# Prologue and first-phase rebalancing: first x load, the split between PE-turned and DVE-turned base tiles, gather schedule, and the order of the base hi/lo split

A Trainium2 kernel in raw Bass, reviewed for correctness before it was run.

## The reference

~~~python
import numpy as np
import jax
import jax.numpy as jnp
def _softmax(x, axis=-1):
    return jax.nn.softmax(x, axis=axis)
def _gelu(x):
    return jax.nn.gelu(x, approximate=True)
def _silu(x):
    return jax.nn.silu(x)
def _sigmoid(x):
    return jax.nn.sigmoid(x)
def _layernorm(x, axis=-1, eps=1e-05):
    m = jnp.mean(x, axis=axis, keepdims=True)
    v = jnp.var(x, axis=axis, keepdims=True)
    return (x - m) / jnp.sqrt(v + eps)
def _scatter_add(tgt, idx, src, axis=0):
    return tgt.at[idx].add(src)
def _segment_sum(src, seg, n):
    return jax.ops.segment_sum(src, seg, n)
kernel_name = 'mk_adaln_ffn_d2_seqx_r4_25aa64'
def setup_inputs(seed: int=0):
    np.random.seed(seed)
    _w = jnp.asarray
    def _rec_inputs():
        import jax
        import jax.numpy as jnp
        _rk = jax.random.key(seed)
        x = -7.109e-05 + 0.9999 * jax.random.normal(jax.random.fold_in(_rk, 1), (32, 64, 1024), jnp.float32)
        _lenS = 64 - jax.random.randint(jax.random.fold_in(_rk, 7), (32,), 0, max(1, 64 // 4) + 1, jnp.int32)
        _lenS2 = 64 - jax.random.randint(jax.random.fold_in(_rk, 8), (32,), 0, max(1, 64 // 4) + 1, jnp.int32)
        itok_B_0_15 = jax.random.randint(jax.random.fold_in(_rk, 11), (32,), 0, 16, jnp.int32)
        return (x, itok_B_0_15)
    x, itok_B_0_15 = _rec_inputs()
    def _L0_cond_setup():
        import jax, jax.numpy as jnp
        import numpy as np
        MAX_LORAS = 16
        IN, OUT = (1024, 1024)
        B, S = (8, 512)
        key = jax.random.key(seed)
        k1, k2, k3 = jax.random.split(key, 3)
        x = jax.random.normal(k1, (B, S, IN), dtype=jnp.float32)
        adapter_ids = jax.random.randint(k2, (B,), 0, MAX_LORAS)
        weight = jax.random.normal(k3, (MAX_LORAS, OUT, IN), dtype=jnp.float32) * 0.02
        return {'x': x, 'adapter_ids': adapter_ids, 'weight': weight}
    _L0_cond_all = _L0_cond_setup()
    _L0_cond_in = {k: v for k, v in _L0_cond_all.items() if k in ('weight',)}
    del _L0_cond_all
    def _L0_ffn_setup():
        import jax, jax.numpy as jnp
        import numpy as np
        B, S, D, O, E, R = (2, 1024, 1024, 1024, 8, 16)
        TOP_K = 2
        SCALING = 32.0 / 16.0
        key = jax.random.key(seed)
        k = jax.random.split(key, 6)
        x = jax.random.normal(k[0], (B, S, D), dtype=jnp.float32)
        W_base = jax.random.normal(k[1], (O, D), dtype=jnp.float32) * 0.02
        b_base = jax.random.normal(k[2], (O,), dtype=jnp.float32) * 0.02
        W_router = jax.random.normal(k[3], (E, D), dtype=jnp.float32) * 0.01
        lora_A = jax.random.normal(k[4], (E, R, D), dtype=jnp.float32) * (1.0 / np.sqrt(D))
        lora_B = jax.random.normal(k[5], (E, O, R), dtype=jnp.float32) * 0.02
        return {'x': x, 'W_base': W_base, 'b_base': b_base, 'W_router': W_router, 'lora_A': lora_A, 'lora_B': lora_B}
    _L0_ffn_all = _L0_ffn_setup()
    _L0_ffn_in = {k: v for k, v in _L0_ffn_all.items() if k in ('W_base', 'b_base', 'W_router', 'lora_A', 'lora_B')}
    del _L0_ffn_all
    def _L1_cond_setup():
        import jax, jax.numpy as jnp
        import numpy as np
        B, C, T = (64, 64, 1024)
        S, D = (16, 64)
        key = jax.random.key(seed)
        k1, k2, k3 = jax.random.split(key, 3)
        x = jax.random.normal(k1, (B, C, T), dtype=jnp.float32)
        condition = jax.random.randint(k2, (B,), 0, S, dtype=jnp.int64)
        bound = float(np.sqrt(6.0 / C))
        weights = jax.random.uniform(k3, (S, C, D), dtype=jnp.float32, minval=-bound, maxval=bound)
        return {'x': x, 'condition': condition, 'weights': weights}
    _L1_cond_all = _L1_cond_setup()
    _L1_cond_in = {k: v for k, v in _L1_cond_all.items() if k in ('weights',)}
    del _L1_cond_all
    def _L1_ffn_setup():
        import jax, jax.numpy as jnp
        import numpy as np
        B, L, H, Dh, M = (4, 512, 16, 64, 256)
        D = H * Dh
        key = jax.random.key(seed)
        kx, ku, kd, kp = jax.random.split(key, 4)
        x = jax.random.normal(kx, (B, L, D), dtype=jnp.float32)
        up = jax.random.normal(ku, (H, Dh, M), dtype=jnp.float32)
        down = jax.random.normal(kd, (H, M, Dh), dtype=jnp.float32)
        perm = jax.random.permutation(kp, D)
        return {'x': x, 'up': up, 'down': down, 'perm': perm}
    _L1_ffn_all = _L1_ffn_setup()
    _L1_ffn_in = {k: v for k, v in _L1_ffn_all.items() if k in ('up', 'down', 'perm')}
    del _L1_ffn_all
    return {'x': x, 'itok_B_0_15': itok_B_0_15, 'L0_cond_weight': _L0_cond_in['weight'], 'L0_ffn_W_base': _L0_ffn_in['W_base'], 'L0_ffn_b_base': _L0_ffn_in['b_base'], 'L0_ffn_W_router': _L0_ffn_in['W_router'], 'L0_ffn_lora_A': _L0_ffn_in['lora_A'], 'L0_ffn_lora_B': _L0_ffn_in['lora_B'], 'L1_cond_weights': _L1_cond_in['weights'], 'L1_ffn_up': _L1_ffn_in['up'], 'L1_ffn_down': _L1_ffn_in['down'], 'L1_ffn_perm': _L1_ffn_in['perm']}
def reference(x, itok_B_0_15, L0_cond_weight, L0_ffn_W_base, L0_ffn_b_base, L0_ffn_W_router, L0_ffn_lora_A, L0_ffn_lora_B, L1_cond_weights, L1_ffn_up, L1_ffn_down, L1_ffn_perm):
    import jax
    import jax.numpy as jnp
    def _L0_cond_ref(x, adapter_ids, weight):
        import jax, jax.numpy as jnp
        import numpy as np
        MAX_LORAS = 16
        IN, OUT = (1024, 1024)
        B, S = (8, 512)
        w = weight[adapter_ids]
        return jnp.einsum('bsi,boi->bso', x, w)
    def _L0_ffn_ref(x, W_base, b_base, W_router, lora_A, lora_B):
        import jax, jax.numpy as jnp
        import numpy as np
        B, S, D, O, E, R = (2, 1024, 1024, 1024, 8, 16)
        TOP_K = 2
        SCALING = 32.0 / 16.0
        d = x.shape[-1]
        n_experts = W_router.shape[0]
        xf = x.reshape(-1, d)
        logits = xf @ W_router.T
        probs = jax.nn.softmax(logits, axis=-1)
        topk_p, topk_i = jax.lax.top_k(probs, TOP_K)
        topk_p = topk_p / jnp.sum(topk_p, axis=-1, keepdims=True)
        w = jnp.sum(jax.nn.one_hot(topk_i, n_experts, dtype=xf.dtype) * topk_p[..., None], axis=1)
        h = jnp.einsum('td,erd->ter', xf, lora_A)
        lora_out = jnp.einsum('ter,eor,te->to', h, lora_B, w) * SCALING
        base = x @ W_base.T + b_base
        return base + lora_out.reshape(x.shape[:-1] + (W_base.shape[0],))
    def _L1_cond_ref(x, condition, weights):
        import jax, jax.numpy as jnp
        import numpy as np
        B, C, T = (64, 64, 1024)
        S, D = (16, 64)
        W = weights[condition]
        return jnp.einsum('bct,bcd->bdt', x, W)
    def _L1_ffn_ref(x, up, down, perm):
        import jax, jax.numpy as jnp
        import numpy as np
        B, L, H, Dh, M = (4, 512, 16, 64, 256)
        D = H * Dh
        b, l, Dm = x.shape
        h, d = (up.shape[0], up.shape[1])
        unperm = jnp.argsort(perm)
        t = x.reshape(b * l, Dm)
        t = t[:, perm]
        t = t.reshape(b * l, h, d)
        t = jnp.einsum('bhd,hdm->bhm', t, up)
        t = jax.nn.gelu(t, approximate=False)
        t = jnp.einsum('bhm,hmd->bhd', t, down)
        t = t.reshape(b * l, h * d)
        t = t[:, unperm]
        out = t.reshape(b, l, Dm)
        return out
    x = x + _L0_ffn_ref(_L0_cond_ref(x, itok_B_0_15, L0_cond_weight), L0_ffn_W_base, L0_ffn_b_base, L0_ffn_W_router, L0_ffn_lora_A, L0_ffn_lora_B)
    x = x + _L1_ffn_ref(_L1_cond_ref(x, itok_B_0_15, L1_cond_weights), L1_ffn_up, L1_ffn_down, L1_ffn_perm)
    return x
_drawn_inputs = setup_inputs
def setup_inputs(seed=0):
    import zlib
    import numpy as np
    out = dict(_drawn_inputs(seed))
    spreads = {}
    factors = {'L0_ffn_b_base': 2.933}
    for name, (base, spread) in spreads.items():
        noise = np.random.default_rng([zlib.crc32(name.encode()), seed]).standard_normal(out[name].shape)
        drawn = base * np.exp(spread * noise) if base else spread * noise
        out[name] = jnp.asarray(drawn.astype(out[name].dtype))
    for name, factor in factors.items():
        out[name] = (out[name] * factor).astype(out[name].dtype)
    return out
~~~

## The kernel before

This version passed the check below.

Parts that the change does not touch are left out, as marked.

~~~python
from contextlib import ExitStack
import concourse.bass as bass
from concourse import mybir
F32 = mybir.dt.float32
F32R = mybir.dt.float32r
I32 = mybir.dt.int32
ALU = mybir.AluOpType
ACT = mybir.ActivationFunctionType
AX_X = mybir.AxisListType.X
P = 128
SEQS, TOK, D = 32, 64, 1024
IDS = 16
EXPERTS, RANK = 8, 16
HEADS, HD, HIDDEN = 16, 64, 256
ER = EXPERTS * RANK
AR = ER + EXPERTS
KT = D // P
SQ = 32
PAIRS = SEQS // 2
GSEQ = 8
GP = GSEQ // 2
GROUPS = SEQS // GSEQ
GT = GSEQ * TOK
STEPS = KT
LAST = GROUPS * STEPS
XBUF = 4
HALF = D // 2
BIG = -3.0e38
SEQ_BITS = 5
CS = KT // 2
SPLIT_ORDER = (0, 1, 2, 3, 5, 6, 7)
C_SLOT = 13
SOON = 5
BUSY = 8
BATCHED = PAIRS - 4
TILE_PIECES = (range(0, 6), range(6, 11), range(11, 16))
GATHERS = range(PAIRS // 4, PAIRS // 4 + KT)
def build(nc, xT, x_seq, ids, adapters, w_base, b_base, lora_a_router, lora_b, mix, up, down, perm, out):
    ctx = ExitStack()
    with ctx:
        def sem(name):
            return ctx.enter_context(nc.semaphore(name))
        start = (nc.sbuf_base + P - 1) // P * P
        used = [0]
        def region(kib):
            used[0] += int(kib * 1024)
# ... lines 47 to 50 left out
        ring = at(weights_at, "ring", [P, KT, 2, D])
        base_t = at(weights_at, "base_t", [P, KT, 2, KT, P], F32R)
        c_at = region(64)
        c_all = at(c_at, "c_all", [P, KT, SEQS * TOK])
# ... lines 55 to 129 left out
        wide = [ctx.enter_context(nc.psum_tensor(f"wide{i}", [P, 2, GT], F32)) for i in range(2)]
        bank4 = ctx.enter_context(nc.psum_tensor("bank4", [P, GT], F32))
        y_wide = ctx.enter_context(nc.psum_tensor("y_wide", [P, 2, GT], F32))
        bank7 = ctx.enter_context(nc.psum_tensor("bank7", [P, GT], F32))
# ... lines 134 to 146 left out
        ids_in, sort_ids_in, perm_in, ar_in, b_in, bias_in, mix_in, up_in = (
            sem(n) for n in ("ids_in", "sort_ids_in", "perm_in", "ar_in", "b_in", "bias_in", "mix_in", "up_in"))
        base_in = [sem(f"base_in{j}") for j in range(KT)]
        x_in_in = [sem(f"x_in_in{i}") for i in range(2)]
        slot_in = [[sem(f"slot_in{z}_{k}") for k in range(KT)] for z in range(2)]
        xres_in = [sem(f"xres_in{i}") for i in range(XBUF)]
        stored = sem("stored")
        down_in = [sem(f"down_in{i}") for i in range(2)]
        waited = sem("waited")
        mix_ready, mix_begun, down_begun, half_kept, x1_first_ok, up_last_in = (
            sem(n) for n in ("mix_ready", "mix_begun", "down_begun", "half_kept", "x1_first_ok", "up_last_in"))
        ident_ok, consts, number_ok, sorting, placed_ok, sorted_done, order_ok = (
            sem(n) for n in ("ident_ok", "consts", "number_ok", "sorting", "placed_ok", "sorted_done", "order_ok"))
        base_four_ok = sem("base_four_ok")
        loads_ok, lists_ok, tile_in, tile_turned, hw_turned_ok, hw_placed = (
            sem(n) for n in ("loads_ok", "lists_ok", "tile_in", "tile_turned", "hw_turned_ok", "hw_placed"))
        rows_ok, row_in_step, row_out_step = (sem(n) for n in ("rows_ok", "row_in_step", "row_out_step"))
        b_tr, b_hi_ok, b_ok, base_tr, base_turned, base_hi_ok, base_ok = (
            sem(n) for n in ("b_tr", "b_hi_ok", "b_ok", "base_tr", "base_turned", "base_hi_ok", "base_ok"))
        block_done, c_tok_ok, turn_done, c_pair_ok, c_kept, last_kept = (
            sem(n) for n in ("block_done", "c_tok_ok", "turn_done", "c_pair_ok", "c_kept", "last_kept"))
        router_done, gap_ok, tanh_ok, chain, hw_ok, hw_tr_done, hw_t_ok = (
            sem(n) for n in ("router_done", "gap_ok", "tanh_ok", "chain", "hw_ok", "hw_tr_done", "hw_t_ok"))
        part_used, c_hi_ok, c_lo_ok, hw_hi_ok, hw_lo_ok, up_hi_ok, up_ok = (
            sem(n) for n in ("part_used", "c_hi_ok", "c_lo_ok", "hw_hi_ok", "hw_lo_ok", "up_hi_ok", "up_ok"))
        c_done, x1_ok, tr_done, x1_tok_ok, y_done, y_hi_ok, y_ok = (
            sem(n) for n in ("c_done", "x1_ok", "tr_done", "x1_tok_ok", "y_done", "y_hi_ok", "y_ok"))
        u_done, act_ok, d_done, fin_ok = (sem(n) for n in ("u_done", "act_ok", "d_done", "fin_ok"))
        x_rows = xT.rearrange("d (g t) -> (d g) t", t=GT)
        out_rows = out.rearrange("d (g t) -> (d g) t", t=GT)
        bias_rows = b_base.rearrange("(d a) -> d a", a=1)
        def over_steps(eng, step, first=2):
# ... lines 179 to 183 left out
            for j in range(first, STEPS):
                step(GROUPS - 1, j)
        def last_seqs(eng):
            return [eng.value_load(order[0:1, 2, (z + 1) * PAIRS - 1:(z + 1) * PAIRS], min_val=0, max_val=SEQS - 1)
                    for z in range(2)]
# ... lines 189 to 214 left out
        def hw_slot(g):
            return bass.ds((g % 2) * GT, GT)
        block = ctx.enter_context(nc.Block(no_gpsimd_drain=True))
        @block.sync
        def _(sp):
            sp.dma_start(perm_sb[:, :], perm).then_inc(perm_in, 16)
            sp.dma_start(my_id[:, :], ids.rearrange("(s a) -> s a", a=1)).then_inc(sort_ids_in, 16)
            sp.dma_start(ids_sb[:, :], ids.rearrange("(a s) -> a s", a=1)).then_inc(ids_in, 16)
            sp.wait_ge(lists_ok, 1)
            def of_order(row, t, z, most):
                return sp.value_load(order[0:1, row, bass.ds(t + z * PAIRS, 1)], min_val=0, max_val=most)
            def first_pair():
                first = of_order(1, 0, 0, IDS - 1)
                for k in range(KT):
                    sp.dma_start(ring[:, k, 0, :], adapters[bass.ds(first, 1), k * P:(k + 1) * P, :]
                                 .rearrange("a p o -> p (a o)")).then_inc(slot_in[0][k], 16)
            def load_pair(t):
                which = [of_order(1, t, z, IDS - 1) for z in range(2)]
                changed = [of_order(3, t, z, 1) for z in range(2)]
                def rows(z, k):
                    sp.dma_start(ring[:, k, z, :], adapters[bass.ds(which[z], 1), k * P:(k + 1) * P, :]
                                 .rearrange("a p o -> p (a o)")).then_inc(slot_in[z][k], 16)
                def rows_of(lists):
# ... lines 238 to 271 left out
            def load_mix(g, p):
                which = [sp.value_load(ids_sb[0:1, bass.ds(g * GSEQ + 2 * p + z, 1)], min_val=0, max_val=IDS - 1)
                         for z in range(2)]
                for z in range(2):
                    sp.dma_start(mix_sb[z * TOK:(z + 1) * TOK, bass.ds(g % 2, 1), p, :],
                                 mix[bass.ds(which[z], 1), :, :].rearrange("a c d -> c a d")).then_inc(mix_in, 16)
            sp.wait_ge(ids_in, 16)
            for p in range(GP):
# ... lines 280 to 306 left out
        def _(pool):
            def on_its_own():
                pool.sem_inc(waited, 1)
            def gather(dst, table, rows, signal):
                pool.indirect_dma_start(dst, None, table, bass.IndirectOffsetOnAxis(ap=rows, axis=0)) \
                    .then_inc(signal, 16)
            def next_row(rows, stepped, j, n):
                pool.tensor_scalar(rows[:, j:j + 1], rows[:, j:j + 1], 1, None, ALU.add).then_inc(stepped, 1)
                pool.wait_ge(stepped, n + 1)
                on_its_own()
            pool.iota(spots[:, 0:2 * SEQS], pattern=[[0, 2], [1, SEQS]], base=0, channel_multiplier=0,
# ... lines 318 to 322 left out
            pool.iota(my_number[:, :], pattern=[[0, 1]], base=0, channel_multiplier=1,
                      allow_small_or_imprecise_dtypes=True).then_inc(number_ok, 1)
            pool.memset(ones[:, :], 1.0).then_inc(number_ok, 1)
            pool.memset(ident[:, :], 0.0).then_inc(ident_ok, 1)
            pool.wait_ge(ident_ok, 1)
            pool.affine_select(out=ident[:, :], in_=ident[:, :], compare_op=ALU.not_equal, fill=1.0, base=0,
                               pattern=[[-1, P]], channel_multiplier=1).then_inc(ident_ok, 1)
            pool.iota(ahead[:, :], pattern=[[-1, EXPERTS]], base=EXPERTS, channel_multiplier=0,
                      allow_small_or_imprecise_dtypes=True).then_inc(consts, 1)
            pool.sem_inc(c_kept, 2)
            pool.wait_ge(perm_in, 16)
            def gather_base(j):
                gather(base_rows[:, j, :, :].rearrange("p k o -> p (k o)"), w_base, perm_sb[:, j:j + 1], base_in[j])
            for j in range(SOON):
                gather_base(j)
            def keep_pair(t):
                seqs = [pool.value_load(order[0:1, 2, bass.ds(t + z * PAIRS, 1)], min_val=0, max_val=SEQS - 1)
                        for z in range(2)]
                pool.wait_ge(c_pair_ok, t * 2 + 2)
                on_its_own()
                for z in range(2):
                    pool.tensor_copy(c_all[:, :, bass.ds(seqs[z] * TOK, TOK)], c_pair[:, :, z * TOK:(z + 1) * TOK]) \
                        .then_inc(c_kept, 1)
            pool.wait_ge(order_ok, 1)
            for t in range(PAIRS - 1):
                keep_pair(t)
                if t % 4 == 0 and t // 4 < KT - SOON:
                    j = t // 4 + SOON
                    if t > 0:
                        pool.wait_ge(tile_turned, t // 4)
                    gather(raw_tile[:, :], w_base, perm_sb[:, j:j + 1], tile_in)
                if t in GATHERS:
                    j = t - GATHERS[0]
                    gather(b_rows[:, j, :], lora_b, perm_sb[:, j:j + 1], b_in)
                    gather(bias[:, j:j + 1], bias_rows, perm_sb[:, j:j + 1], bias_in)
            pool.wait_ge(base_hi_ok, 5)
            on_its_own()
            pool.tensor_tensor(base_t[:, 4, 1, :, :], base_rows[:, 4, :, :], base_t[:, 4, 0, :, :].bitcast(F32),
                               ALU.subtract).then_inc(base_four_ok, 1)
            pool.wait_ge(rows_ok, 2)
            pool.wait_ge(tile_turned, KT - SOON)
            pool.wait_ge(hw_placed, BATCHED * 2 + 8)
            for s in range(XBUF):
                next_row(row_in, row_in_step, s, s)
                gather(xres[:, s, :], x_rows, row_in[:, s:s + 1], xres_in[s])
            def store(g, j, src):
                pool.indirect_dma_start(out_rows, bass.IndirectOffsetOnAxis(ap=row_out[:, j:j + 1], axis=0),
                                        src, None).then_inc(stored, 16)
            def finish(g, j):
                b, nj = j % XBUF, (j + XBUF) % STEPS
                refills = not late(g, j, XBUF)
                for n in [j] if refills else range(j, STEPS) if late(g, j, XBUF) and j == XBUF else []:
                    next_row(row_out, row_out_step, n, g * STEPS + n)
                if refills:
                    next_row(row_in, row_in_step, nj, g * STEPS + j + XBUF)
                pool.wait_ge(fin_ok, g * STEPS + j + 1)
                if refills:
                    on_its_own()
# ... lines 381 to 385 left out
            for j in range(STEPS):
                finish(GROUPS - 1, j)
            pool.wait_ge(stored, LAST * 16)
        @block.tensor
        def _(pe):
# ... lines 391 to 397 left out
            def adapter_blocks(i, half, ks, landed):
                for k in ks:
                    if k == 0:
                        pe.wait_ge(x_in_in[half], i * 32 + 32)
                    for z in range(2):
                        pe.wait_ge(slot_in[z][k], landed[z])
# ... lines 404 to 409 left out
            def twin_blocks(ks):
                for k in ks:
                    if k == 0:
                        pe.wait_ge(x_in_in[0], 32)
                    pe.wait_ge(slot_in[0][k], 16)
                    for h in range(2):
# ... lines 416 to 431 left out
            def turn_hw(t):
                pe.wait_ge(hw_ok, t + 1)
                for z in range(2):
                    half = slice(z * ER // 2, (z + 1) * ER // 2)
# ... lines 436 to 438 left out
            def turn_base(j):
                pe.wait_ge(base_in[j], 16)
                if j >= 3:
                    pe.wait_ge(base_turned, j - 2)
                transposes(base_set(j), [base_rows[:, j, k, :] for k in range(KT)], base_tr)
            def stay_busy():
# ... lines 445 to 455 left out
            pe.matmul(sorted_ps[:, 0:4 * SEQS], ones[:, :], placed[:, :], start=True, stop=True).then_inc(sorted_done, 1)
            pe.wait_ge(ident_ok, 2)
            for j in range(SOON):
                turn_base(j)
            stay_busy()
            twin_blocks(range(KT))
            pe.wait_ge(loads_ok, 1)
            pe.wait_ge(base_turned, SOON)
            pe.wait_ge(ar_in, 16)
            landed = landings(1)
# ... lines 466 to 579 left out
            def first_step():
                pe.wait_ge(base_ok, 1)
                for part in range(CS):
                    base_leads(0, 0, part)
                pe.wait_ge(base_ok, 2)
                pe.wait_ge(hw_t_ok, (PAIRS - 1 - BATCHED) * 2)
                base_leads(0, 1, 0)
                base_leads(0, 1, 1)
                pe.wait_ge(hw_ok, PAIRS)
                pe.transpose(last_hw_ps[:, 0:P], hw[:, :], ident[:, :]).then_inc(hw_tr_done, 1)
                base_leads(0, 1, 2)
                base_leads(0, 1, 3)
# ... lines 592 to 624 left out
            def step(g, j):
                if early(g, j, 1):
                    first_step()
                    return
                if early(g, j, 2):
                    second_step()
                    return
                if early(g, j, 3):
                    third_step()
                    return
                if early(g, j, 6) and j == 5:
                    pe.wait_ge(base_ok, KT - 1)
                g1, j1 = (g, j - 1) if j >= 1 else (g - 1, STEPS - 1)
                g2, j2 = (g, j - 2) if j >= 2 else (g - 1, STEPS + j - 2)
                g3, j3 = (g, j - 3) if j >= 3 else (g - 1, STEPS + j - 3)
                for part in range(CS):
                    base(g, j, part)
                lora(g, j)
                if late(g, j, 1):
                    last_steps()
                    return
# ... lines 646 to 652 left out
        def _(act):
# ... lines 654 to 656 left out
            def out_of_acc(t, half):
                act.wait_ge(block_done, (t + 1) * KT)
                nc.scalar.copy(c_tok[:, 0:HALF], acc[half][0][:, :]).then_inc(c_tok_ok, 1)
            def turned(t):
                act.wait_ge(turn_done, 1)
                act.wait_ge(c_kept, t * 2 + 2)
                nc.scalar.copy(c_pair[:, 0:KT // 2, :], turn_ps[0][:, :].rearrange("p (k t) -> p k t", t=P)) \
                    .then_inc(c_pair_ok, 1)
            def keep_last(half, seqs):
                for z in range(2):
                    nc.scalar.copy(c_all[:, half * KT // 2:(half + 1) * KT // 2, bass.ds(seqs[z] * TOK, TOK)],
                                   turn_ps[half][:, :].rearrange("p (k z t) -> p k z t", z=2, t=TOK)[:, :, z, :]) \
                        .then_inc(last_kept, 1)
            def tanh(t):
                act.wait_ge(gap_ok, t + 1)
                nc.scalar.activation(th, gap, ACT.Tanh, scale=0.5).then_inc(tanh_ok, 1)
            def base_leading(j):
                act.wait_ge(block_done, (PAIRS - 1) * KT + j + 1)
                nc.scalar.copy(base_t[:, j, 0, :, :], base_rows[:, j, :, :]).then_inc(base_hi_ok, 1)
            def load_x(t, half):
                for z in range(2):
                    seq = act.value_load(order[0:1, 2, bass.ds(t + z * PAIRS, 1)], min_val=0, max_val=SEQS - 1)
                    act.dma_start(x_in[:, half, z, :, :],
                                  x_seq[bass.ds(seq, 1), :, :, :].rearrange("a p k t -> p (a k) t")) \
                        .then_inc(x_in_in[half], 16)
            def next_x(t, half):
                act.wait_ge(block_done, (t + 1) * KT)
                load_x(t + 2, half)
            def base_copied(j):
                act.wait_ge(base_tr, j + 1)
                for h in range(2):
                    last = nc.scalar.copy(base_rows[:, j, h * KT // 2:(h + 1) * KT // 2, :],
                                          base_set(j)[h][:, :].rearrange("p (k o) -> p k o", o=P))
                last.then_inc(base_turned, 1)
            def tile_kept(i):
                act.wait_ge(tile_turned, i + 1)
                nc.scalar.copy(base_rows[:, bass.ds(i + SOON, 1), :, :].rearrange("p a k o -> p (a k o)"), c_tok[:, :]) \
                    .then_inc(base_turned, 1)
            def hw_put(i):
                act.wait_ge(hw_turned_ok, i + 1)
                for n in range(4):
                    for z in range(2):
                        seq = act.value_load(order[0:1, 2, bass.ds(i * 4 + n + z * PAIRS, 1)], min_val=0, max_val=SEQS - 1)
                        nc.scalar.copy(hw_t[:, bass.ds(seq * TOK, TOK)], hw_lines[:, n, z * TOK:(z + 1) * TOK]) \
                            .then_inc(hw_placed, 1)
            act.sem_inc(hw_placed, 8)
            act.wait_ge(lists_ok, 1)
            load_x(0, 0)
            for j in range(SOON):
                base_copied(j)
            load_x(1, 1)
            for half in range(2):
                next_x(half, half)
                tanh(half)
            with act.Fori(0, KT - SOON) as i:
                for n in range(4):
                    next_x(i * 4 + 2 + n, n % 2)
                    tanh(i * 4 + 2 + n)
                    if n == 2:
                        tile_kept(i)
                        hw_put(i)
            for j in range(0, 5):
                base_leading(j)
            tanh(PAIRS - 2)
            for j in range(5, 7):
                base_leading(j)
            seqs = last_seqs(act)
            out_of_acc(PAIRS - 1, 1)
            act.wait_ge(b_tr, 1)
            act.wait_ge(base_four_ok, 1)
            for h in range(2):
                last = nc.scalar.copy(b_hi[:, h * KT // 2:(h + 1) * KT // 2, :],
                                      b_ps[h][:, :].rearrange("p (j o) -> p j o", o=P))
            last.then_inc(b_hi_ok, 1)
            turned(PAIRS - 1)
            keep_last(0, seqs)
            def c_leading(g, part):
                ks = slice(part * KT // CS, (part + 1) * KT // CS)
                if part > 0 and not (isinstance(g, int) and g == 0):
                    act.wait_ge(part_used, (g - 1) * CS + part + 1)
                nc.scalar.copy(c_hi_of(g, part), c_all[:, ks, bass.ds(g * GT, GT)]).then_inc(c_hi_ok, 1)
            def hw_leading(g):
                nc.scalar.copy(hw_hi[:, hw_slot(g)], hw_t[:, bass.ds(g * GT, GT)]).then_inc(hw_hi_ok, 1)
            def gelu(g, j, i):
                act.wait_ge(u_done, (g * STEPS + j) * 2 + i // 2 + 1)
                nc.scalar.activation(act_of(g, j)[:, i, :], u_ps[i][:, :], ACT.Gelu).then_inc(act_ok, 1)
            def x1_tokens(way, x1_tok, ps):
                act.wait_ge(tr_done, way + 1)
                nc.scalar.copy(x1_tok[:, :], ps[:, :]).then_inc(x1_first_ok if way == 0 else x1_tok_ok, 1)
            def up_leading(g, j):
                up_raw, up_hi, _ = up_split(g, j)
                if late(g, j, 1):
                    act.wait_ge(up_last_in, 32)
                else:
                    act.wait_ge(up_in, (g * STEPS + j) * 32 + 32)
                nc.scalar.copy(up_hi[:, :], up_raw[:, :]).then_inc(up_hi_ok, 1)
            def y_leading(g, j):
                act.wait_ge(y_done, g * STEPS + j + 1)
                nc.scalar.copy(y_split(g, j)[0][:, :].rearrange("f (p z t) -> f p z t", z=2, t=TOK), y_ps)                     .then_inc(y_hi_ok, 1)
            def mix_here(g):
                act.wait_ge(mix_in, (g + 1) * (GSEQ * 16))
                nc.scalar.copy(mix_now[:, :, :], mix_sb[:, bass.ds(g % 2, 1), :, :].rearrange("c a p d -> c (a p) d")) \
                    .then_inc(mix_ready, 1)
            def step(g, j):
                g1, j1 = (g, j - 1) if j >= 1 else (g - 1, STEPS - 1)
                if early(g, j, 1):
                    act.wait_ge(base_ok, 4)
                    act.wait_ge(c_kept, PAIRS * 2)
                    act.wait_ge(last_kept, 4)
                    for part in range(CS):
                        c_leading(g, part)
                    tanh(PAIRS - 1)
                    base_leading(7)
                    up_leading(g, j)
                    act.wait_ge(base_ok, 5)
                    act.wait_ge(hw_t_ok, (PAIRS - BATCHED) * 2)
                    hw_leading(g)
                    mix_here(g)
                    return
                if early(g, j, 2):
                    x1_tokens(0, x1_tok, tr_ps)
                    y_leading(g1, j1)
                    return
                g2, j2 = (g, j - 2) if j >= 2 else (g - 1, STEPS + j - 2)
                splits = j == STEPS - 1 and not late(g, j, 1)
                if splits:
                    for part in range(1, CS):
# ... lines 784 to 791 left out
                    y_leading(g1, j1)
                if j == 0:
                    mix_here(g)
                gelu(g2, j2, 3)
                up_leading(g1, j1)
                if late(g, j, 1):
                    up_leading(g, j)
                if j == 5 and not late(g, j, STEPS):
                    hw_leading(g + 1)
                    act.wait_ge(base_ok, KT - 1)
                    c_leading(g + 1, 0)
            over_steps(act, step)
            y_leading(GROUPS - 1, STEPS - 1)
            for i in range(4):
                gelu(GROUPS - 1, STEPS - 2, i)
            for i in range(4):
                gelu(GROUPS - 1, STEPS - 1, i)
        @block.vector
        def _(dve):
            LINKS = 13
# ... lines 812 to 843 left out
            nc.vector.tensor_scalar(order[:, 1, :], order[:, 0, :], SEQ_BITS, None, ALU.logical_shift_right) \
                .then_inc(lists_ok, 1)
            dve.wait_ge(lists_ok, 1)
            sorted_by(nc.vector.tensor_tensor(order[:, 3, 1:SEQS], order[:, 1, 1:SEQS], order[:, 1, 0:SEQS - 1],
                                              ALU.not_equal))
# ... lines 849 to 862 left out
            for rows in (row_in, row_out):
                nc.vector.tensor_scalar(rows[:, :], perm_sb[:, :], GROUPS, -1, ALU.mult, ALU.add).then_inc(rows_ok, 1)
            dve.wait_ge(consts, 1)
            def out_of_acc(t, half):
                dve.wait_ge(block_done, (t + 1) * KT)
                nc.vector.tensor_copy(c_tok[:, HALF:D], acc[half][1][:, :]).then_inc(c_tok_ok, 1)
            def turn_pair(t, half):
                dve.wait_ge(block_done, (t + 1) * KT)
# ... lines 871 to 884 left out
            def route(t, hw_out=hw[:, :]):
# ... lines 886 to 900 left out
                link(nc.vector.reduce_max(m2, rest[:, :], AX_X))
                nc.vector.tensor_tensor(gap, m1, m2, ALU.subtract).then_inc(gap_ok, 1)
                link(nc.vector.scalar_tensor_tensor(out=score[:, :], in0=rest[:, :], scalar=m2,
                                                    in1=ahead[:, :], op0=ALU.is_equal, op1=ALU.mult))
# ... lines 905 to 912 left out
                nc.vector.tensor_tensor(hw_out.rearrange("p (e r) -> p e r", r=RANK),
                                        h_l[:, 0:ER].rearrange("p (e r) -> p e r", r=RANK),
                                        mixw[:, :].rearrange("p (e a) -> p e a", a=1).broadcast_to([P, EXPERTS, RANK]),
                                        ALU.mult).then_inc(hw_ok, 1)
                assert n[0] == LINKS
            def hw_turned(t, hw_ps=hw_ps):
# ... lines 919 to 921 left out
                for z in range(2):
                    nc.vector.tensor_copy(hw_t[:, bass.ds(seqs[z] * TOK, TOK)], hw_ps[:, z * TOK:(z + 1) * TOK]) \
                        .then_inc(hw_t_ok, 1)
            def keep_last(half, seqs):
                for z in range(2):
                    nc.vector.tensor_copy(c_all[:, half * KT // 2:(half + 1) * KT // 2, bass.ds(seqs[z] * TOK, TOK)],
                                          turn_ps[half][:, :].rearrange("p (k z t) -> p k z t", z=2, t=TOK)[:, :, z, :]) \
                        .then_inc(last_kept, 1)
            def base_rest(j):
                dve.wait_ge(base_hi_ok, j + 1)
                nc.vector.tensor_tensor(base_t[:, j, 1, :, :], base_rows[:, j, :, :],
                                        base_t[:, j, 0, :, :].bitcast(F32), ALU.subtract).then_inc(base_ok, 1)
            def turn_tile(i, pieces):
                if pieces[0] == 0:
                    dve.wait_ge(tile_in, (i + 1) * 16)
                    dve.wait_ge(base_turned, i + SOON)
                for n in pieces:
                    q, r = n // 4, n % 4
                    last = nc.vector.transpose(
                        c_tok[r * SQ:(r + 1) * SQ, :].rearrange("p (k o) -> p k o", o=P)[:, :, q * SQ:(q + 1) * SQ],
                        raw_tile[q * SQ:(q + 1) * SQ, :].rearrange("p (k o) -> p k o", o=P)[:, :, r * SQ:(r + 1) * SQ])
                if pieces[-1] == 15:
                    last.then_inc(tile_turned, 1)
            def turn_four(i):
                dve.wait_ge(hw_ok, i * 4 + 4)
                dve.wait_ge(hw_placed, i * 8 + 8)
                for q in range(P // SQ):
                    for r in range(P // SQ):
                        last = nc.vector.transpose(hw_lines[q * SQ:(q + 1) * SQ, :, r * SQ:(r + 1) * SQ],
                                                   hw_four[r * SQ:(r + 1) * SQ, :, q * SQ:(q + 1) * SQ])
                last.then_inc(hw_turned_ok, 1)
            def pair(t, half):
                turn_pair(t, half)
                hw_turned(t - 1)
                route(t)
            turn_pair(0, 0)
            route(0)
            with dve.Fori(0, KT - SOON) as i:
                for n in range(4):
                    t = i * 4 + 1 + n
                    turn_pair(t, (n + 1) % 2)
                    if n < 3:
                        turn_tile(i, TILE_PIECES[n])
                    else:
                        turn_four(i)
                    route(t, hw_four[:, (n + 1) % 4, :])
            pair(PAIRS - 3, 1)
            turn_pair(PAIRS - 2, 0)
            for j in SPLIT_ORDER[0:3]:
                base_rest(j)
            seqs = last_seqs(dve)
            hw_turned(PAIRS - 3)
            route(PAIRS - 2)
            out_of_acc(PAIRS - 1, 1)
            base_rest(SPLIT_ORDER[3])
            turned(PAIRS - 1)
            keep_last(1, seqs)
            hw_turned(PAIRS - 2)
            dve.wait_ge(b_hi_ok, 1)
            for h in range(2):
                ks = slice(h * KT // 2, (h + 1) * KT // 2)
                last = nc.vector.tensor_tensor(b_lo[:, ks, :], b_ps[h][:, :].rearrange("p (j o) -> p j o", o=P),
                                               b_hi[:, ks, :].bitcast(F32), ALU.subtract)
            last.then_inc(b_ok, 1)
            dve.wait_ge(bias_in, KT * 16)
            def c_rest(g, part):
                ks = slice(part * KT // CS, (part + 1) * KT // CS)
                dve.wait_ge(c_hi_ok, g * CS + part + 1)
                nc.vector.tensor_tensor(c_lo[:, ks, bass.ds(g * GT, GT)], c_all[:, ks, bass.ds(g * GT, GT)],
                                        c_hi_of(g, part).bitcast(F32), ALU.subtract).then_inc(c_lo_ok, 1)
            def hw_rest(g):
                dve.wait_ge(hw_hi_ok, g + 1)
                nc.vector.tensor_tensor(hw_lo[:, bass.ds(g * GT, GT)], hw_t[:, bass.ds(g * GT, GT)],
                                        hw_hi[:, hw_slot(g)].bitcast(F32), ALU.subtract).then_inc(hw_lo_ok, 1)
            def layer0_out(g, j):
                b = j % XBUF
# ... lines 998 to 1001 left out
            def up_rest(g, j):
                up_raw, up_hi, up_lo = up_split(g, j)
                dve.wait_ge(up_hi_ok, g * STEPS + j + 1)
                nc.vector.tensor_tensor(up_lo[:, :], up_raw[:, :], up_hi[:, :].bitcast(F32),
                                        ALU.subtract).then_inc(up_ok, 1)
            def y_rest(g, j):
                dve.wait_ge(y_hi_ok, g * STEPS + j + 1)
                y_hi, y_lo = y_split(g, j)
                nc.vector.tensor_tensor(y_lo[:, :].rearrange("f (p z t) -> f p z t", z=2, t=TOK), y_ps,
                                        y_hi[:, :].bitcast(F32).rearrange("f (p z t) -> f p z t", z=2, t=TOK),
                                        ALU.subtract).then_inc(y_ok, 1)
            def result(g, j):
                b, n = j % XBUF, g * STEPS + j
                to = xres[:, b, :] if late(g, j, XBUF) else out_sb[:, :]
                dve.wait_ge(d_done, n + 1)
                if early(g, j, 1):
                    dve.wait_ge(base_ok, 6)
                elif not late(g, j, XBUF):
                    dve.wait_ge(stored, n * 16)
                if halved(g, j):
                    nc.vector.tensor_tensor(xres[:, b, :], half_ps[:, :], xres[:, b, :], ALU.add).then_inc(half_kept, 1)
                    dve.wait_ge(half_kept, n + 1)
                if late(g, j, 1):
                    for h, cols in enumerate(halves(g, j)):
                        dve.wait_ge(d_done, n + 1 + h)
                        last = nc.vector.tensor_tensor(xres[:, b, cols], d_bank(g, j, cols)[:, cols], xres[:, b, cols],
# ... lines 1028 to 1031 left out
            def x1_turned(g, j, x1_tok=x1_tok):
                b = j % XBUF
                dve.wait_ge(x1_ok, g * STEPS + j + 1)
                if not early(g, j, 2):
                    dve.wait_ge(y_done, g * STEPS + j)
                for q in range(P // SQ):
                    for f in range(P // SQ):
                        last = nc.vector.transpose(
                            x1_tok[q * SQ:(q + 1) * SQ, :].rearrange("p (c f) -> p c f", f=P)[:, :, f * SQ:(f + 1) * SQ],
                            xres[f * SQ:(f + 1) * SQ, b, :].rearrange("p (c q t) -> p c q t", c=GP, t=SQ)[:, :, q, :])
                last.then_inc(x1_tok_ok, 1)
            def step(g, j):
                g1, j1 = (g, j - 1) if j >= 1 else (g - 1, STEPS - 1)
                g3, j3 = (g, j - 3) if j >= 3 else (g - 1, STEPS + j - 3)
                if early(g, j, 1):
                    route(PAIRS - 1)
                    base_rest(SPLIT_ORDER[4])
                    c_rest(g, 0)
                    hw_turned(PAIRS - 1, last_hw_ps)
                    c_rest(g, 1)
                    c_rest(g, 2)
                    c_rest(g, 3)
                    hw_rest(g)
                    layer0_out(g, j)
                    return
                if j == STEPS - 1 and not late(g, j, 1):
                    c_rest(g + 1, 1)
                layer0_out(g, j)
# ... lines 1060 to 1075 left out
                    x1_turned(g, j)
                    up_rest(g1, j1)
                    return
                if not early(g, j, 3):
                    result(g3, j3)
                x1_turned(g, j)
                up_rest(g1, j1)
                y_rest(g1, j1)
                if early(g, j, 4):
                    base_rest(SPLIT_ORDER[j + 3])
                if j == 5 and not late(g, j, STEPS):
                    hw_rest(g + 1)
                    c_rest(g + 1, 0)
            over_steps(dve, step, 5)
            y_rest(GROUPS - 1, STEPS - 1)
            result(GROUPS - 1, STEPS - 3)
            result(GROUPS - 1, STEPS - 2)
            result(GROUPS - 1, STEPS - 1)
def kernel(x, itok_B_0_15, L0_cond_weight, L0_ffn_W_base, L0_ffn_b_base, L0_ffn_W_router, L0_ffn_lora_A,
           L0_ffn_lora_B, L1_cond_weights, L1_ffn_up, L1_ffn_down, L1_ffn_perm):
    import numpy as np
    import concourse.bacc as bacc
    from concourse.bass_utils import run_bass_kernel_spmd
    x, L0_cond_weight, lora_a, lora_b, router, up, down = (
# ... lines 1100 to 1116 left out
    args = [nc.dram_tensor(f"{k}_dram", a.shape, mybir.dt.from_np(a.dtype), kind="ExternalInput").ap()
            for k, a in arrays.items()]
    out = nc.dram_tensor("out_dram", (D, SEQS * TOK), F32, kind="ExternalOutput").ap()
# ... lines 1120 to 1123 left out
~~~

## The change

The change shortens the start of the kernel and takes work off GpSimd. Four base-weight tiles are turned on TensorE instead of five. The fifth goes through the VectorE 32×32 transpose before the pair loop, and its low-part subtraction moves from GpSimd to VectorE through a new `SPLIT_ORDER`. The first x load moves to the sync queue ahead of the adapters, ScalarE starts its PSUM copies without waiting for the sort, the `lora_b` and bias gathers start earlier, and `turn_four` is split over two pairs.

~~~diff
--- before.py
+++ after.py
@@ -27,15 +27,16 @@
 HALF = D // 2
 BIG = -3.0e38
 SEQ_BITS = 5
 CS = KT // 2
-SPLIT_ORDER = (0, 1, 2, 3, 5, 6, 7)
+SPLIT_ORDER = (0, 1, 2, 4, 3, 5, 6, 7)
 C_SLOT = 13
-SOON = 5
-BUSY = 8
+SOON = 4
+LOOPED = KT - SOON - 1
+BUSY = 4
 BATCHED = PAIRS - 4
 TILE_PIECES = (range(0, 6), range(6, 11), range(11, 16))
-GATHERS = range(PAIRS // 4, PAIRS // 4 + KT)
+GATHERS = {j + 1: (j,) for j in range(KT)}
 def build(nc, xT, x_seq, ids, adapters, w_base, b_base, lora_a_router, lora_b, mix, up, down, perm, out):
     ctx = ExitStack()
     with ctx:
         def sem(name):
@@ -156,9 +157,8 @@
         mix_ready, mix_begun, down_begun, half_kept, x1_first_ok, up_last_in = (
             sem(n) for n in ("mix_ready", "mix_begun", "down_begun", "half_kept", "x1_first_ok", "up_last_in"))
         ident_ok, consts, number_ok, sorting, placed_ok, sorted_done, order_ok = (
             sem(n) for n in ("ident_ok", "consts", "number_ok", "sorting", "placed_ok", "sorted_done", "order_ok"))
-        base_four_ok = sem("base_four_ok")
         loads_ok, lists_ok, tile_in, tile_turned, hw_turned_ok, hw_placed = (
             sem(n) for n in ("loads_ok", "lists_ok", "tile_in", "tile_turned", "hw_turned_ok", "hw_placed"))
         rows_ok, row_in_step, row_out_step = (sem(n) for n in ("rows_ok", "row_in_step", "row_out_step"))
         b_tr, b_hi_ok, b_ok, base_tr, base_turned, base_hi_ok, base_ok = (
@@ -223,8 +223,12 @@
             sp.wait_ge(lists_ok, 1)
             def of_order(row, t, z, most):
                 return sp.value_load(order[0:1, row, bass.ds(t + z * PAIRS, 1)], min_val=0, max_val=most)
             def first_pair():
+                for z in range(2):
+                    seq = of_order(2, 0, z, SEQS - 1)
+                    sp.dma_start(x_in[:, 0, z, :, :], x_seq[bass.ds(seq, 1), :, :, :]
+                                 .rearrange("a p k t -> p (a k) t")).then_inc(x_in_in[0], 16)
                 first = of_order(1, 0, 0, IDS - 1)
                 for k in range(KT):
                     sp.dma_start(ring[:, k, 0, :], adapters[bass.ds(first, 1), k * P:(k + 1) * P, :]
                                  .rearrange("a p o -> p (a o)")).then_inc(slot_in[0][k], 16)
@@ -342,24 +346,21 @@
                 on_its_own()
                 for z in range(2):
                     pool.tensor_copy(c_all[:, :, bass.ds(seqs[z] * TOK, TOK)], c_pair[:, :, z * TOK:(z + 1) * TOK]) \
                         .then_inc(c_kept, 1)
+            pool.wait_ge(x_in_in[0], 32)
+            on_its_own()
+            gather(raw_tile[:, :], w_base, perm_sb[:, SOON:SOON + 1], tile_in)
             pool.wait_ge(order_ok, 1)
             for t in range(PAIRS - 1):
                 keep_pair(t)
-                if t % 4 == 0 and t // 4 < KT - SOON:
-                    j = t // 4 + SOON
-                    if t > 0:
-                        pool.wait_ge(tile_turned, t // 4)
+                if t % 4 == 0 and t // 4 < LOOPED:
+                    j = t // 4 + SOON + 1
+                    pool.wait_ge(tile_turned, t // 4 + 1)
                     gather(raw_tile[:, :], w_base, perm_sb[:, j:j + 1], tile_in)
-                if t in GATHERS:
-                    j = t - GATHERS[0]
+                for j in GATHERS.get(t, ()):
                     gather(b_rows[:, j, :], lora_b, perm_sb[:, j:j + 1], b_in)
                     gather(bias[:, j:j + 1], bias_rows, perm_sb[:, j:j + 1], bias_in)
-            pool.wait_ge(base_hi_ok, 5)
-            on_its_own()
-            pool.tensor_tensor(base_t[:, 4, 1, :, :], base_rows[:, 4, :, :], base_t[:, 4, 0, :, :].bitcast(F32),
-                               ALU.subtract).then_inc(base_four_ok, 1)
             pool.wait_ge(rows_ok, 2)
             pool.wait_ge(tile_turned, KT - SOON)
             pool.wait_ge(hw_placed, BATCHED * 2 + 8)
             for s in range(XBUF):
@@ -632,9 +633,9 @@
                 if early(g, j, 3):
                     third_step()
                     return
                 if early(g, j, 6) and j == 5:
-                    pe.wait_ge(base_ok, KT - 1)
+                    pe.wait_ge(base_ok, KT)
                 g1, j1 = (g, j - 1) if j >= 1 else (g - 1, STEPS - 1)
                 g2, j2 = (g, j - 2) if j >= 2 else (g - 1, STEPS + j - 2)
                 g3, j3 = (g, j - 3) if j >= 3 else (g - 1, STEPS + j - 3)
                 for part in range(CS):
@@ -688,10 +689,10 @@
                     last = nc.scalar.copy(base_rows[:, j, h * KT // 2:(h + 1) * KT // 2, :],
                                           base_set(j)[h][:, :].rearrange("p (k o) -> p k o", o=P))
                 last.then_inc(base_turned, 1)
             def tile_kept(i):
-                act.wait_ge(tile_turned, i + 1)
-                nc.scalar.copy(base_rows[:, bass.ds(i + SOON, 1), :, :].rearrange("p a k o -> p (a k o)"), c_tok[:, :]) \
+                act.wait_ge(tile_turned, i + 2)
+                nc.scalar.copy(base_rows[:, bass.ds(i + SOON + 1, 1), :, :].rearrange("p a k o -> p (a k o)"), c_tok[:, :]) \
                     .then_inc(base_turned, 1)
             def hw_put(i):
                 act.wait_ge(hw_turned_ok, i + 1)
                 for n in range(4):
@@ -699,17 +700,19 @@
                         seq = act.value_load(order[0:1, 2, bass.ds(i * 4 + n + z * PAIRS, 1)], min_val=0, max_val=SEQS - 1)
                         nc.scalar.copy(hw_t[:, bass.ds(seq * TOK, TOK)], hw_lines[:, n, z * TOK:(z + 1) * TOK]) \
                             .then_inc(hw_placed, 1)
             act.sem_inc(hw_placed, 8)
-            act.wait_ge(lists_ok, 1)
-            load_x(0, 0)
+            act.wait_ge(ident_ok, 2)
+            nc.scalar.copy(th, ident[:, 0:1])
             for j in range(SOON):
                 base_copied(j)
+            act.wait_ge(lists_ok, 1)
             load_x(1, 1)
+            tile_kept(-1)
             for half in range(2):
                 next_x(half, half)
                 tanh(half)
-            with act.Fori(0, KT - SOON) as i:
+            with act.Fori(0, LOOPED) as i:
                 for n in range(4):
                     next_x(i * 4 + 2 + n, n % 2)
                     tanh(i * 4 + 2 + n)
                     if n == 2:
@@ -722,9 +725,9 @@
                 base_leading(j)
             seqs = last_seqs(act)
             out_of_acc(PAIRS - 1, 1)
             act.wait_ge(b_tr, 1)
-            act.wait_ge(base_four_ok, 1)
+            act.wait_ge(base_ok, 4)
             for h in range(2):
                 last = nc.scalar.copy(b_hi[:, h * KT // 2:(h + 1) * KT // 2, :],
                                       b_ps[h][:, :].rearrange("p (j o) -> p j o", o=P))
             last.then_inc(b_hi_ok, 1)
@@ -759,17 +762,17 @@
                     .then_inc(mix_ready, 1)
             def step(g, j):
                 g1, j1 = (g, j - 1) if j >= 1 else (g - 1, STEPS - 1)
                 if early(g, j, 1):
-                    act.wait_ge(base_ok, 4)
+                    act.wait_ge(base_ok, 5)
                     act.wait_ge(c_kept, PAIRS * 2)
                     act.wait_ge(last_kept, 4)
                     for part in range(CS):
                         c_leading(g, part)
                     tanh(PAIRS - 1)
                     base_leading(7)
                     up_leading(g, j)
-                    act.wait_ge(base_ok, 5)
+                    act.wait_ge(base_ok, 6)
                     act.wait_ge(hw_t_ok, (PAIRS - BATCHED) * 2)
                     hw_leading(g)
                     mix_here(g)
                     return
@@ -797,9 +800,9 @@
                 if late(g, j, 1):
                     up_leading(g, j)
                 if j == 5 and not late(g, j, STEPS):
                     hw_leading(g + 1)
-                    act.wait_ge(base_ok, KT - 1)
+                    act.wait_ge(base_ok, KT)
                     c_leading(g + 1, 0)
             over_steps(act, step)
             y_leading(GROUPS - 1, STEPS - 1)
             for i in range(4):
@@ -932,49 +935,55 @@
                 nc.vector.tensor_tensor(base_t[:, j, 1, :, :], base_rows[:, j, :, :],
                                         base_t[:, j, 0, :, :].bitcast(F32), ALU.subtract).then_inc(base_ok, 1)
             def turn_tile(i, pieces):
                 if pieces[0] == 0:
-                    dve.wait_ge(tile_in, (i + 1) * 16)
-                    dve.wait_ge(base_turned, i + SOON)
+                    dve.wait_ge(tile_in, (i + 2) * 16)
+                    dve.wait_ge(base_turned, i + SOON + 1)
                 for n in pieces:
                     q, r = n // 4, n % 4
                     last = nc.vector.transpose(
                         c_tok[r * SQ:(r + 1) * SQ, :].rearrange("p (k o) -> p k o", o=P)[:, :, q * SQ:(q + 1) * SQ],
                         raw_tile[q * SQ:(q + 1) * SQ, :].rearrange("p (k o) -> p k o", o=P)[:, :, r * SQ:(r + 1) * SQ])
                 if pieces[-1] == 15:
                     last.then_inc(tile_turned, 1)
-            def turn_four(i):
-                dve.wait_ge(hw_ok, i * 4 + 4)
-                dve.wait_ge(hw_placed, i * 8 + 8)
-                for q in range(P // SQ):
+            def turn_four(i, qs):
+                if qs[0] == 0:
+                    dve.wait_ge(hw_ok, i * 4 + 4)
+                    dve.wait_ge(hw_placed, i * 8 + 8)
+                for q in qs:
                     for r in range(P // SQ):
                         last = nc.vector.transpose(hw_lines[q * SQ:(q + 1) * SQ, :, r * SQ:(r + 1) * SQ],
                                                    hw_four[r * SQ:(r + 1) * SQ, :, q * SQ:(q + 1) * SQ])
-                last.then_inc(hw_turned_ok, 1)
+                if qs[-1] == P // SQ - 1:
+                    last.then_inc(hw_turned_ok, 1)
             def pair(t, half):
                 turn_pair(t, half)
                 hw_turned(t - 1)
                 route(t)
+            turn_tile(-1, range(0, 16))
             turn_pair(0, 0)
             route(0)
-            with dve.Fori(0, KT - SOON) as i:
+            with dve.Fori(0, LOOPED) as i:
                 for n in range(4):
                     t = i * 4 + 1 + n
                     turn_pair(t, (n + 1) % 2)
                     if n < 3:
                         turn_tile(i, TILE_PIECES[n])
                     else:
-                        turn_four(i)
+                        turn_four(i, range(1, 4))
                     route(t, hw_four[:, (n + 1) % 4, :])
+                    if n == 2:
+                        turn_four(i, range(0, 1))
             pair(PAIRS - 3, 1)
             turn_pair(PAIRS - 2, 0)
             for j in SPLIT_ORDER[0:3]:
                 base_rest(j)
-            seqs = last_seqs(dve)
             hw_turned(PAIRS - 3)
             route(PAIRS - 2)
+            base_rest(SPLIT_ORDER[3])
+            seqs = last_seqs(dve)
             out_of_acc(PAIRS - 1, 1)
-            base_rest(SPLIT_ORDER[3])
+            base_rest(SPLIT_ORDER[4])
             turned(PAIRS - 1)
             keep_last(1, seqs)
             hw_turned(PAIRS - 2)
             dve.wait_ge(b_hi_ok, 1)
@@ -1014,9 +1023,9 @@
                 b, n = j % XBUF, g * STEPS + j
                 to = xres[:, b, :] if late(g, j, XBUF) else out_sb[:, :]
                 dve.wait_ge(d_done, n + 1)
                 if early(g, j, 1):
-                    dve.wait_ge(base_ok, 6)
+                    dve.wait_ge(base_ok, 7)
                 elif not late(g, j, XBUF):
                     dve.wait_ge(stored, n * 16)
                 if halved(g, j):
                     nc.vector.tensor_tensor(xres[:, b, :], half_ps[:, :], xres[:, b, :], ALU.add).then_inc(half_kept, 1)
@@ -1044,9 +1053,9 @@
                 g1, j1 = (g, j - 1) if j >= 1 else (g - 1, STEPS - 1)
                 g3, j3 = (g, j - 3) if j >= 3 else (g - 1, STEPS + j - 3)
                 if early(g, j, 1):
                     route(PAIRS - 1)
-                    base_rest(SPLIT_ORDER[4])
+                    base_rest(SPLIT_ORDER[5])
                     c_rest(g, 0)
                     hw_turned(PAIRS - 1, last_hw_ps)
                     c_rest(g, 1)
                     c_rest(g, 2)
@@ -1081,9 +1090,9 @@
                 x1_turned(g, j)
                 up_rest(g1, j1)
                 y_rest(g1, j1)
                 if early(g, j, 4):
-                    base_rest(SPLIT_ORDER[j + 3])
+                    base_rest(SPLIT_ORDER[j + 4])
                 if j == 5 and not late(g, j, STEPS):
                     hw_rest(g + 1)
                     c_rest(g + 1, 0)
             over_steps(dve, step, 5)
~~~

## The check

The check is the build for the chip, then a run in the instruction-level simulator with its race detector on. The run must end, and the outputs must be finite and agree with the reference within bounds. The ways it can end:

A. it passes
B. a data race: two accesses to the same memory (SBUF, PSUM or DRAM) that nothing orders, a PSUM bank conflict among them
C. a semaphore race: a wait that different increments can meet, or an increment or clear that is not ordered with a wait and can change what the wait sees
D. deadlock or hang: instructions wait on each other for ever, whether the build finds the cycle, the simulator stops, or the run times out
E. NaN or inf turns up in an output or on the way
F. wrong values: finite, but they differ from the reference by more than the check allows
G. a read of memory that was never written or still holds another tile's data, or an access out of bounds
H. the build refuses the kernel: no space, an operand or instruction that the hardware rules do not allow, or a check of the builder such as low-precision accumulation
I. the chip stops the program with an error

## The review, before the run

**Tile pipeline counts.** `LOOPED` is 8 − 4 − 1 = 3, the same trip count as before, so `BATCHED` = 12 still fits.
- `tile_in` gets 16 from the early gather, then 16 each at t = 0, 4, 8. The waits `(i + 2) * 16` for i = −1..2 are 16, 32, 48, 64.
- `base_turned` gets 4 from `base_copied`, 1 from `tile_kept(-1)` and 3 from the loop. DVE waits `i + SOON + 1` = 4, 5, 6, 7.
- `tile_turned` reaches 4. Pool waits 1, 2, 3 before each refill of `raw_tile`, then `KT - SOON` = 4.
- `tile_kept` writes `base_rows` 4, 5, 6, 7.
- `c_tok` is rewritten by `turn_tile(0)` only after `base_turned` ≥ 5, so ACT has finished reading it.

**Start-up cycles.** ACT `tile_kept(-1)` needs DVE, which needs `tile_in` and `base_turned` ≥ 4. `tile_in` needs Pool past `x_in_in[0]` ≥ 32, which needs SP past `lists_ok`. Nothing on that path waits for ACT beyond `base_copied`. PE issues the sort matmul before `turn_base`, so no loop closes.

**`x_in_in[0]`.** SP now supplies the first 32. ACT adds more only after `block_done` ≥ 8, which PE reaches after its own wait for 32. The new Pool wait therefore needs both first DMAs, and no later increment can stand in for one. SP reads `order` row 2 after `lists_ok`, the same guard ACT used for this load.

**`base_ok`.** DVE is the only incrementer. The order 0, 1, 2, 4, 3, 5, 6, 7 gives these sets:
- ≥ 4 is {0,1,2,4}, and it replaces `base_four_ok` before `b_hi`.
- ≥ 5 adds tile 3, before `c_leading`.
- ≥ 6 adds tile 5, before `hw_leading`.
- ≥ 7 adds tile 6, before the first `result`.
- ≥ 8 adds tile 7.

Each raised wait covers at least what the old one covered. DVE calls `result(0, 0)` in step 3, after `SPLIT_ORDER[6]` in step 2, so the count is already 7 and DVE does not block itself. PE's wait for 8 at j = 5 is met by `SPLIT_ORDER[7]` in step 3. A hidden PE wait of 4 that used to mean tile 3 would still be safe: PE consumes `c_hi`, which ACT writes only after `base_ok` ≥ 5.

**End of phase one.** `base_rest(4)` follows `route(14)`, and ACT `base_leading(4)` precedes `tanh(14)`. ACT's wait for 4 before `b_hi` is met before DVE reaches `turned(15)`, so there is no cycle. `seqs` is still loaded before `keep_last(1, seqs)`.

**`turn_four` split.** The q = 0 part waits `hw_ok` ≥ 4i + 4 right after `route(4i+3)`, and `hw_placed` ≥ 8i + 8. Parts 1..3 run before `route(4i+4)` overwrites slot 0. `hw_turned_ok` still rises once per trip.

**`th` preload.** The copy reads a finished `ident`. It is ordered before `tanh(0)` through `base_turned`, DVE and `gap_ok`.

**`xres`.** The removed Pool wait on `base_hi_ok` also delayed these gathers. The remaining waits on `tile_turned` and `hw_placed` look like guards for the storage being reused, but the layout is not shown.

**Least trust.** `base_copied` used to follow `lists_ok`, so `turn_base(3)` and `stay_busy()` came after DVE's reads of `sorted_ps`. That ordering is gone. The first three base sets take six banks straight after the sort matmul, so `sorted_ps` should lie in the other two, which `twin_blocks` fills. `twin_blocks` is safe because its slots land after `lists_ok`. `stay_busy`'s target bank is not shown; if it is the `sorted_ps` bank and there is no wait, PE writes under a DVE read. The PSUM page of the Trainium skill says such conflicts go by bank and quadrant, not by address. Earlier first writes of `raw_tile`, `c_tok` and `b_rows` carry a similar, smaller aliasing risk.

**Numerics.** Tile 4 moves to an exact DVE transpose and the same fp32 subtraction, so values should not move.

Chances: A 77%, B 11%, C 3%, D 4%, E 0.5%, F 2%, G 1%, H 1%, I 0.5%.

Forecast: A

## The result

The version passed the check. It also gave the right result on a Trainium2 chip.

## Which parts matter

Each of these was run through the same check:

- the change without its part at lines 771 to 937 (from `act.wait_ge(base_ok, 5)`) of the kernel before: read memory that it had not written, or went out of bounds ("RuntimeError: Attempt to read data for sbuf tensor raw_tile_97 (id: 54) accessed memory that's uninitialized")

## Why

The rewritten waits of `turn_tile` on VectorE are the part that the one run with a part left out bears on. `turn_tile(-1, range(0, 16))` now runs before the pair loop with i = −1. The new waits are `dve.wait_ge(tile_in, (i + 2) * 16)`, which is 16, and `dve.wait_ge(base_turned, i + SOON + 1)`, which is 4. The first holds the transposes until Pool's early gather into `raw_tile` has landed all 16 counts.

The run without the part at lines 771 to 937 put the old expressions back. At i = −1 they give a `tile_in` wait of 0 and a `base_turned` wait of 3. Nothing then kept the transpose behind the gather, which itself sits after `pool.wait_ge(x_in_in[0], 32)`. The simulator reported uninitialised `raw_tile`, and `turn_tile` is its only reader in the printed code. That part also held ACT's `base_ok` waits of 6 and `KT`. The run stopped on `raw_tile`, so it says nothing about those two.

**Tile pipeline.** The gathers into `raw_tile` are one early and three at t = 0, 4, 8. The VectorE waits for i = −1, 0, 1, 2 are 16, 32, 48, 64. Before each refill Pool runs `pool.wait_ge(tile_turned, t // 4 + 1)`, that is 1, 2, 3, so no gather overwrites a tile still being turned. `c_tok` is protected by `base_turned`: 4 counts from `base_copied`, then one per `tile_kept`. Thus `turn_tile(0)` waits for 5, after `tile_kept(-1)` has read `c_tok`. Leaving `tile_kept` at `i + 1` would have let `tile_kept(-1)` wait for 0 and copy too early (not run).

**The order of `base_ok`.** VectorE is its only incrementer in the printed code, so a count names a set of tiles. With `SPLIT_ORDER = (0, 1, 2, 4, 3, 5, 6, 7)`, `act.wait_ge(base_ok, 4)` includes tile 4, which `base_four_ok` used to stand for. A plain ascending order would have made that 4 mean tiles 0 to 3 (not run). The later ACT and VectorE waits rise by one, to 5, 6, 7 and `KT`, and still cover the tiles they covered before. In `result(0, 0)` VectorE waits for 7 increments of its own. It has issued them by then, the seventh in step 2, ahead of that call in step 3.

**Start-up.** The early gather needs 32 on `x_in_in[0]`. SP supplies it in `first_pair` after `sp.wait_ge(lists_ok, 1)`. In VectorE's code the increment of `lists_ok` stands before `turn_tile(-1)`. In Pool's code the `gather_base` calls stand before the new wait. In ACT's code `base_copied` stands before `tile_kept(-1)`. Each of these comes before the new wait on its own engine, so the printed lines close no cycle. ACT's first addition to `x_in_in[0]` comes after `block_done` reaches 8, which follows PE's own wait for 32.

**`turn_four` in two parts.** The q = 0 part follows `route(4i+3)` and waits for `hw_ok` 4i + 4. Parts 1 to 3 come before `route(4i+4)` rewrites slot 0 of `hw_four`. `hw_turned_ok` rises only with the last part.

The evidence does not settle which lines protect any storage shared by the early `raw_tile`, `b_rows` and `c_tok` writes, nor which bank `stay_busy` uses, because those lines are left out. The pass shows that the race detector found no conflict there, not why.

## On a chip

The check's race detector looks for accesses that nothing orders and reported none, while the PSUM page of the Trainium skill says the chip neither arbitrates nor stalls when two engines meet in one bank and quadrant. The earlier PE and ACT start is one place where a missed conflict could matter. The chip run gave the right result, but for other timings the document shows only the race detector's clean run.

## The review in hindsight

The forecast was right. The deciding step was the count of the tile pipeline: "The waits `(i + 2) * 16` for i = −1..2 are 16, 32, 48, 64", set against one early gather and three in the loop. The run with a part left out confirms that the change needs new waits there, since the old waits let `raw_tile` be read unwritten.

The treatment of `base_ok` as sets of tiles rather than numbers was also the right method. One gap remains there: only "A hidden PE wait of 4" was considered. A left-out PE wait of 5 or 6 would also have changed meaning, since 5 formerly included tile 5. The printed `pe.wait_ge(base_ok, KT)` at j = 5 closes this for that step and later: it comes before `base(g, j, part)`, which by its arguments concerns tile 5 there. For the left-out earlier steps there is only the pass.

The least-trusted place, `sorted_ps` against `stay_busy()`, was a fair doubt that the printed lines could not close. The run found nothing there.

## What to carry to other kernels

When a loop gains a peeled trip with index −1, evaluate every wait in the shared helper at that index; a threshold of 0 is no wait at all, and in the run with the old waits unwritten memory was read. When one engine takes over another's work and reports it on an existing semaphore, write out which items each count now includes and compare that with what every waiter needed before. Recount the refill wait, the consumer wait and the release wait together, and do not assume that they move by the same amount: here the `tile_in` and `tile_turned` waits rose by one tile for the same i, while the `base_turned` wait stayed at i + 5 because `SOON` fell by one.
